# A change to a kernel

A Trainium2 kernel in raw Bass. Each change is traced through the code before it is run; then its result is given, and at the end why.

## The inputs

The reference program's inputs, by name, type and shape:

~~~text
x: float32 [2500, 256]
src: int32 [40000]
dst: int32 [40000]
edge_weight: float32 [40000]
L0_gnn_W0: float32 [256, 256]
L0_gnn_al0: float32 [8, 32]
L0_gnn_ar0: float32 [8, 32]
L0_gnn_b0: float32 [256]
L0_gnn_W1: float32 [256, 256]
L0_gnn_al1: float32 [8, 32]
L0_gnn_ar1: float32 [8, 32]
L0_gnn_b1: float32 [256]
L2_gnn_wn0: float32 [256, 512]
L2_gnn_wr0: float32 [256, 512]
L2_gnn_b0: float32 [512]
L2_gnn_wn1: float32 [512, 256]
L2_gnn_wr1: float32 [512, 256]
L2_gnn_b1: float32 [256]
L2_gnn_wn2: float32 [256, 128]
L2_gnn_wr2: float32 [256, 128]
L2_gnn_b2: float32 [128]
L2_gnn_dw0: float32 [128, 256]
L2_gnn_db0: float32 [256]
L2_gnn_dw1: float32 [256, 512]
L2_gnn_db1: float32 [512]
L2_gnn_dw2: float32 [512, 256]
L2_gnn_db2: float32 [256]
L3_gnn_W: float32 [4, 256, 64]
L3_gnn_a: float32 [4, 1, 128]
~~~

## The kernel

This version passes the check below. Parts that the changes do not touch are left out, as marked.

~~~python
import concourse.bass as bass
from concourse import mybir
from contextlib import ExitStack
P = 128
N = 2500
E = 40000
D = 256
NT = (N + P - 1) // P
NP = NT * P
LAST = N - (NT - 1) * P
NCH = (E + P - 1) // P
NG = (NCH + P - 1) // P
CENTRE = NP // 2
FAR = 1.0e6
BIG = float(2 ** 60)
# ... lines 16 to 22 stand in the diff
    def __init__(self, eng, sem):
        self.eng, self.sem, self.base, self.n = eng, sem, 0, 0
    def __call__(self, ins):
        ins.then_inc(self.sem, 1)
        self.n += 1
        return ins
    def wait(self):
        self.eng.wait_ge(self.sem, self.base + self.n)
    def begin(self, i, per):
        self.start, self.per = self.base + self.n, per
# ... lines 33 to 36 left out
def build(nc, x, src, dst, ew, gat0, gat1, sage, dec, gat3, out):
    f32, f16, bf16, i32 = mybir.dt.float32, mybir.dt.float16, mybir.dt.bfloat16, mybir.dt.int32
    ALU, ACT, AX = mybir.AluOpType, mybir.ActivationFunctionType, mybir.AxisListType
    ds = bass.ds
    top = ExitStack()
    with top:
        def sb(name, shape, dt, ctx=top):
            return ctx.enter_context(nc.sbuf_tensor(name, shape, dt))
        names = [0]
        used = []
        class Phase(ExitStack):
            def sb(self, name, shape, dt):
                names[0] += 1
                return self.enter_context(nc.sbuf_tensor(f"{name}_{names[0]}", shape, dt))
# ... lines 51 to 53 left out
            def sem(self, name):
                names[0] += 1
                handle = nc.alloc_semaphore(f"{name}_{names[0]}")
                self.callback(lambda: used.append(handle))
                return handle
# ... lines 59 to 65 left out
        C = sb("C", [P, NT * NP], f16)
        HB = sb("HB", [P, NT * 264], f32)
        R = sb("R", [P, NT * 528], f32)
        Rh = R[:, :].bitcast(f16)
# ... lines 70 to 78 left out
        wd = nc.dram_tensor("wd", [D * D, 1], f32, kind="Internal").ap()
# ... lines 80 to 92 left out
        def hold(eng, sem, value):
            eng.wait_ge(sem, value)
            eng.sem_inc(dum, 1)
# ... lines 96 to 98 left out
        def rows_in(eng, dest, dram, sem):
            eng.dma_start(dest[:, 0:(NT - 1) * D].rearrange("p (t f) -> p t f", f=D),
                          dram[0:(NT - 1) * P, :].rearrange("(t p) f -> p t f", p=P)).then_inc(sem, 16)
            eng.dma_start(dest[0:LAST, (NT - 1) * D:NT * D], dram[(NT - 1) * P:N, :]).then_inc(sem, 16)
        with Phase() as ph:
# ... lines 104 to 119 left out
            s_xz, s_set, s_in, s_rf, s_t, s_ev, s_lohi, s_all, s_iota, s_z, s_st, s_v = (
                ph.sem(n) for n in ("xz", "set", "in", "rf", "t", "ev", "lohi", "all", "iota", "z", "st", "v"))
# ... lines 122 to 148 left out
            def _(sp):
                sp.wait_ge(s_set, 4)
                full = NCH - 1 - (NG - 1) * P
                for q, a in enumerate((src, dst, ew)):
# ... lines 153 to 157 left out
                    sp.dma_start(raw[q][full:full + 1, (NG - 1) * P:(NG - 1) * P + E - (NCH - 1) * P],
                                 a[(NCH - 1) * P:E].rearrange("(c j) -> c j", c=1)).then_inc(s_in, 16)
                sp.dma_start(wd.rearrange("(p c) a -> p (c a)", p=P), zero[:, :]).then_inc(s_st, 16)
# ... lines 161 to 271 left out
        with Phase() as ph:
# ... lines 273 to 280 left out
            s_c, s_oh, s_used, s_out, s_same, s_late, s_abs, s_kdone = (
                ph.sem(n) for n in ("c", "oh", "used", "out", "same", "late", "abs", "kd"))
            s_key = [ph.sem(f"key{w}") for w in range(2)]
            s_x = ph.sem("x")
# ... lines 285 to 291 left out
            def _(g):
# ... lines 293 to 299 left out
                with g.Fori(0, NT * DR // 2) as j:
                    for w in range(2):
# ... lines 302 to 304 left out
                        g.tensor_tensor(same[:, w, :, :], keyr[:, w, :, :],
                                        keyT[:, ds(i * 4, 4)].unsqueeze(2).to_broadcast([P, 4, P]),
                                        ALU.subtract).then_inc(s_same, 1)
# ... lines 308 to 321 left out
            def _(a):
                a.sem_inc(s_late, 8)
                a.sem_inc(s_kdone, 2)
                with a.Fori(0, NT // 2) as half:
                    for side in range(2):
# ... lines 327 to 340 left out
                        for b in SHARED + OWN:
                            dest = C[:, :].rearrange("p (s d) -> p s d", d=NP)[:, b * PERBANK:(b + 1) * PERBANK, ds(t * P, P)]
                            a.activation(dest, bank(b, side).rearrange("p (s d) -> p s d", d=P), ACT.Copy).then_inc(s_out, 1)
# ... lines 344 to 359 left out
            def _(pe):
                pe.sem_inc(s_used, 4)
                pe.sem_inc(s_out, NB + 1)
                with pe.Fori(0, NT // 2) as half:
                    for side in range(2):
# ... lines 365 to 367 left out
                        def four(i, opening):
                            for u in range(4):
                                pe.wait_ge(s_oh, (before + i) * 8 + u * 2 + 2)
                                for s in range(NT):
                                    b, q = divmod(s, PERBANK)
                                    first_ = opening and u == 0 and q == 0
                                    if first_ and b in [OWN[0]] + SHARED:
                                        pe.wait_ge(s_out, t * NB + 1 + (b in SHARED and 1 + SHARED.index(b)))
# ... lines 376 to 381 left out
        with Phase() as ph:
            s_w = ph.sem("w")
# ... lines 384 to 398 left out
        def norm_memory(ph):
            return {**{n: ph.sb(n, [P, w * NT], f32) for n, w in (("st", 6), ("mv", 2), ("sd", 1), ("nmr", 1))},
                    **{n: ph.sem(n) for n in ("s_add", "s_bn", "s_mv", "s_sd", "s_rs")}}
# ... lines 402 to 428 left out
        def attention(gat, nh, dh, split, norm, sgn, AB, scatter):
# ... lines 430 to 432 left out
            with Phase() as ph:
# ... lines 434 to 443 left out
                s_w, s_wx, s_xn, s_T, s_xT, s_M, s_out, s_v, s_rd = (
                    ph.sem(n) for n in ("w", "wx", "xn", "T", "xT", "M", "out", "v", "rd"))
                block = ph.enter_context(nc.Block())
                @block.sync
                def _(sp):
# ... lines 449 to 461 left out
                    sp.dma_start(rowd[0:nh, :], rT[:, :]).then_inc(s_rd, 16)
                    sp.wait_ge(s_rd, 16)
                @block.vector
                def _(v):
                    ch = Chain(v, s_v)
                    v.wait_ge(s_w, 16 * (3 * nh if split else 3))
# ... lines 468 to 481 left out
                    def turned(t, u):
# ... lines 483 to 485 left out
                    def result(t, u):
                        hold(v, s_M, t + 3)
                        v.tensor_copy(AB[:, ds(t * 2 * nh, 2 * nh)], psH[u][:, D:W2]).then_inc(s_out, 1)
# ... lines 489 to 492 left out
                    def step(t, before, u):
                        turned(t, u)
                        result(before, 1 - u)
                    skewed(v, turned, step, result)
                @block.scalar
                def _(a):
                    if norm:
                        norm_scalar(a, m_)
                    with a.Fori(0, NT // 2) as i:
                        for u in range(2):
                            t = i * 2 + u
                            hold(a, s_T, t + 1)
                            if norm:
                                a.activation(xn[:, u, :], XB[:, ds(t * D, D)], ACT.Relu, bias=m_["nmr"][:, ds(t, 1)],
                                             scale=m_["sd"][:, ds(t, 1)]).then_inc(s_xn, 1)
                            else:
                                a.activation(xn[:, u, :], HB[:, ds(t * D, D)], ACT.Copy).then_inc(s_xn, 1)
                @block.tensor
                def _(pe):
                    pe.sem_inc(s_T, 2)
                    pe.sem_inc(s_M, 2)
# ... lines 514 to 520 left out
                    def product(t, u):
# ... lines 522 to 525 left out
                        for k in range(K):
                            m = pe.matmul(psR[u][:, :], Wx[:, k, D + nh:W2], xT[:, u, k * P:(k + 1) * P],
                                          start=k == 0, stop=k == K - 1)
                        m.then_inc(s_M, 1)
                    def step(t, before, u):
                        turn(t, u)
                        product(before, 1 - u)
                    skewed(pe, turn, step, product)
            cw = dh + 1
            S2 = nh * 2 * cw
            UV = Rh[:, 0:NT * 2 * S2].rearrange("p (t l c) -> p t l c", l=2, c=S2)
            VP = HB[:, :].bitcast(f16)[:, 0:NT * S2].rearrange("p (t l c) -> p t l c", l=2, c=S2 // 2)
            TH = NT * nh
            heads = Phase()
            with heads as hp:
# ... lines 541 to 546 stand in the diff
                    tt2 = ph.sb("tt2", [P, TH], f32)
                    top1, most = ph.sb("top1", [P, nh + 1], f32), ph.sb("most", [P, nh + 1], f32)
                    kap = ph.sb("kap", [P, 1], f32)
                    F = ph.sb("F", [P, 2, S2], f32)
                    s_vp, s_v, s_top, s_all, s_e, s_ex, s_fac, s_F, s_FV, s_hi, s_lo = (
                        ph.sem(n) for n in ("vp", "v", "top", "all", "e", "ex", "fac", "F", "FV", "hi", "lo"))
                    block = ph.enter_context(nc.Block())
                    th = lambda q: q[:, :].rearrange("p (t h) -> p t h", h=nh)
                    cv, rv = ABv[:, :, 0:nh], ABv[:, :, nh:2 * nh]
                    def side(eng, t, u, w, q, s_done):
                        Fv = F[:, u, :].rearrange("p (h w c) -> p h w c", w=2, c=cw)
                        Ht = HB[:, ds(t * D, D)].rearrange("p (h d) -> p h d", d=dh)
                        qt = q[:, ds(t * nh, nh)].unsqueeze(2)
                        hold(eng, s_lo, t + 1)
                        eng.tensor_tensor(Fv[:, :, w, 0:dh], Ht, qt.to_broadcast([P, nh, dh]), ALU.mult).then_inc(s_done, 1)
                        eng.tensor_copy(Fv[:, :, w, dh:cw], qt).then_inc(s_done, 1)
                    @block.gpsimd
                    def _(g):
# ... lines 565 to 567 left out
                        with g.Fori(0, NT // 2) as i:
                            for u in range(2):
                                side(g, i * 2 + u, u, 1, V, s_FV)
                    @block.vector
                    def _(v):
                        ch = Chain(v, s_v)
                        ch(v.tensor_scalar(th(XC), cv, float(sgn), None, ALU.mult))
                        ch(v.tensor_scalar(th(cB), cv, BIG, None, ALU.mult))
                        if not split:
                            ch(v.tensor_scalar(th(cN), cv, -BIG, None, ALU.mult))
                        ch(v.tensor_reduce(top1[:, nh:nh + 1], hmax[:, :], AX.X, ALU.max))
                        ch.wait()
                        ch(v.tensor_scalar(XC[:, TH - nh:TH], XC[:, TH - nh:TH], padneg[:, 0:1], None, ALU.add))
                        ch.wait()
                        ch(v.tensor_reduce(top1[:, 0:nh], XC[:, :].rearrange("p (t h) -> p h t", h=nh), AX.X, ALU.max))
# ... lines 583 to 585 left out
                        A = most[:, 0:nh].unsqueeze(1).to_broadcast([P, NT, nh])
                        ch(v.tensor_tensor(th(XC), th(XC), A, ALU.subtract))
                        ch(v.tensor_tensor(th(tt), rv, A, ALU.add if sgn > 0 else ALU.subtract))
                        ch(v.tensor_scalar(kap[:, :], most[:, nh:nh + 1], 1.0, None, ALU.max))
# ... lines 590 to 595 left out
                            ch(v.tensor_scalar(tt2[:, :], tt[:, :], 1 - SLOPE, 0.0, ALU.mult, ALU.max))
                            ch.wait()
                            ch(v.tensor_scalar(tt[:, :], tt[:, :], -(1 - SLOPE), 0.0, ALU.mult, ALU.max))
                            ch.wait()
                            ch(v.tensor_scalar(tt2[:, :], tt2[:, :], 80.0, None, ALU.min))
                            ch(v.tensor_scalar(tt[:, :], tt[:, :], 80.0, None, ALU.min))
                        ch(v.reciprocal(kap[:, :], kap[:, :]))
                        ch.wait()
                        v.tensor_scalar(kap[:, :], kap[:, :], TOP * LO, None, ALU.mult).then_inc(s_e, 1)
                        v.wait_ge(s_ex, 4)
# ... lines 606 to 611 stand in the diff
                            hold(v, s_hi, t + 1)
                            v.scalar_tensor_tensor(UV[:, ds(t, 1), 1, :], UV[:, ds(t, 1), 0, :], -LO,
                                                   F[:, u, :].unsqueeze(1), ALU.mult, ALU.add).then_inc(s_lo, 1)
                        def step(t, before, u):
                            side(v, t, u, 0, U, s_F)
                            low(before, 1 - u)
                        skewed(v, lambda t, u: side(v, t, u, 0, U, s_F), step, low)
                    @block.scalar
                    def _(a):
                        a.wait_ge(s_e, 1)
                        a.activation(U[:, :], XC[:, :], ACT.Exp).then_inc(s_ex, 1)
                        a.activation(V[:, :], XC[:, :], ACT.Exp, scale=SLOPE).then_inc(s_ex, 1)
                        a.activation(F1[:, :], tt[:, :], ACT.Exp).then_inc(s_ex, 1)
                        a.activation(F2[:, :], tt2[:, :], ACT.Exp).then_inc(s_ex, 1)
                        def high(t, u):
                            hold(a, s_F, t * 2 + 2)
                            hold(a, s_FV, t * 2 + 2)
                            a.activation(UV[:, ds(t, 1), 0, :], F[:, u, :].unsqueeze(1), ACT.Copy,
                                         scale=1 / LO).then_inc(s_hi, 1)
                        def plain(t, u):
                            if not split:
                                hold(a, s_lo, t + 3)
                                uv = Rh[:, ds(t * 2 * S2, 2 * S2)].rearrange("p (l h w c) -> p l h w c", l=2, w=2, c=cw)
                                vp = HB[:, :].bitcast(f16)[:, ds(t * S2, S2)].rearrange("p (l h c) -> p l h c", l=2, c=cw)
                                a.activation(vp, uv[:, :, :, 1], ACT.Copy, scale=-1.0).then_inc(s_vp, 1)
                        def step(t, before, u):
# ... lines 638 to 643 stand in the diff
                RG = 10
                NB = (RG + 2) // 3
                SG = 4
                on_act = [[s for s in range(NT) if split or s % SG < SG - 1 or (p, s) in MORE_ON_ACT] for p in range(PARTS)]
                compared = lambda h, p, s: (h * sum(map(len, on_act)) + sum(map(len, on_act[:p])) +
                                            sum(q < s for q in on_act[p]))
                assert RG == TP * (2 if split else 1)
                with Phase() as ph:
                    rows = ph.sb("rows", [P, 2, W], f32)
                    Rm = ph.sb("Rm", [P, SG, W], bf16)
                    M = ph.sb("M", [P, SG, W], f16)
                    Mn = ph.sb("Mn", [P, SG, W], f16) if split else None
                    tl = ph.sb("tl", [P, RG, cw if split else 2 * cw], f32)
                    stash = None if split else ph.sb("stash", [P, TP, dh], f32)
                    q1 = ph.sb("q1", [P, TP, cw], f32)
                    rec = ph.sb("rec", [P, TP], f32)
                    if scatter:
                        wi, wv = ([ph.sb(f"{n}{w}", [P, 1], dt) for w in range(2)] for n, dt in (("wi", i32), ("wv", f32)))
                    XW = cw if split else 2 * cw
                    ps = [[ph.ps(f"ps{b}{j}", [P, 3 * 2 * XW]) for j in range(NB)] for b in range(2)]
                    s_row = [ph.sem(f"row{b}") for b in range(2)]
                    s_R, s_M, s_cut, s_P, s_E, s_tl, s_v, s_wc, s_wd = (
                        ph.sem(n) for n in ("R", "M", "cut", "P", "E", "tl", "v", "wc", "wd"))
                    block = ph.enter_context(nc.Block())
                    def region(b, r, l0=0, l1=2):
                        return ps[b][r // 3][:, (r % 3) * 2 * XW + l0 * XW:(r % 3) * 2 * XW + l1 * XW]
                    def banks(b, l):
                        for j in range(NB):
                            n = min(3, RG - 3 * j)
                            yield 3 * j, n, ps[b][j][:, 0:n * 2 * XW].rearrange("p (r l c) -> p r l c", l=2, c=XW)[:, :, l, :]
                    @block.sync
                    def _(sp):
                        with sp.Fori(0, nh) as h:
                            for p in range(PARTS):
                                sp.wait_ge(s_M, (h * PARTS + p) * NT + NT)
                                sp.dma_start(rows[:, p % 2, :], rowd[ds(h, 1), p * W:(p + 1) * W].to_broadcast([P, W])
                                             ).then_inc(s_row[p % 2], 16)
                    def landed(eng, h, p):
                        hold(eng, s_row[p % 2], (h * (PARTS // 2) + p // 2 + 1) * 16)
                    def parts_in_order(eng, steps, rest):
                        def body(h, opening):
                            for p in range(PARTS):
                                landed(eng, h, p)
                                steps(h, p, 0, SG)
                                before = (h, p - 1) if p else None if opening else (h - 1, PARTS - 1)
                                rest(h, p, before)
                        body(0, True)
                        return body
                    @block.scalar
                    def _(a):
                        def steps(h, p, s0, s1):
                            for s in range(s0, s1):
                                if s in on_act[p]:
                                    g = (h * PARTS + p) * NT + s
                                    hold(a, s_M, g + 1 + 2 * NT - SG)
                                    a.activation(Rm[:, s % SG, :], rows[:, p % 2, :], ACT.Relu,
                                                 bias=cB[:, ds(h + s * nh, 1)]).then_inc(s_R, 1)
                        def evacuate(h, p):
                            q = h * PARTS + p
                            hold(a, s_P, (q + 1) * NT + SG)
                            hold(a, s_E, q + 2)
                            for r, n, part in banks(p % 2, 1):
                                ins = a.activation(tl[:, r:r + n, :], part, ACT.Copy, scale=1 / LO)
                            ins.then_inc(s_tl, 1)
                        def rest(h, p, before):
                            if before:
                                evacuate(*before)
                            steps(h, p, SG, NT)
                        body = parts_in_order(a, steps, rest)
                        with a.Fori(1, nh) as h:
                            body(h, False)
                        evacuate(nh - 1, PARTS - 1)
                    @block.vector
                    def _(v):
                        v.sem_inc(s_M, 2 * NT)
                        v.sem_inc(s_E, 2)
                        ch = Chain(v, s_v)
# ... lines 721 to 726 stand in the diff
                            between = list(between)
                            for s in range(s0, s1):
                                g, u = (h * PARTS + p) * NT + s, s % SG
                                Cs = C[:, s * NP + p * W:s * NP + (p + 1) * W]
                                if s in on_act[p]:
                                    v.wait_ge(s_R, compared(h, p, s) + 1)
                                    v.wait_ge(s_P, g + 1)
                                    v.tensor_tensor(M[:, u, :], Rm[:, u, :], Cs, ALU.min).then_inc(s_cut if split else s_M, 1)
                                else:
                                    v.wait_ge(s_P, g + 1)
                                    v.scalar_tensor_tensor(M[:, u, :], rows[:, p % 2, :], cN[:, ds(h + s * nh, 1)], Cs,
                                                           ALU.is_gt, ALU.mult).then_inc(s_M, 1)
                                if split and s:
                                    low_part(g - 1, s - 1, p)
                                if between:
                                    between.pop(0)()
                            if split and s1 == NT:
                                low_part(g, s, p)
                            assert not between
                        def evacuation(h, p):
                            q = h * PARTS + p
                            factor = lambda Fq: Fq[:, :].rearrange("p (t h) -> p t h", h=nh)[
                                :, p * TP:(p + 1) * TP, ds(h, 1)].to_broadcast([P, TP, cw])
                            xu, xv = (tl[:, 0:TP, :], tl[:, TP:2 * TP, :]) if split else (tl[:, :, 0:cw], tl[:, :, cw:2 * cw])
                            room = HB[:, 0:NT * nh * cw] if split else R[:, :]
                            room = room.rearrange("p (t c) -> p t c", t=NT)
                            held = not split and p == 0
                            o = stash[:, :, :] if held else room[:, p * TP:(p + 1) * TP, ds(h * cw, dh)]
                            def add():
                                hold(v, s_tl, q + 1)
                                for r, n, part in banks(p % 2, 0):
                                    ch(v.tensor_tensor(tl[:, r:r + n, :], part, tl[:, r:r + n, :], ALU.add))
                            def scale():
# ... lines 760 to 762 left out
                            def both():
                                ch.wait()
                                v.tensor_tensor(q1[:, :, :], q1[:, :, :], xv, ALU.add).then_inc(s_E, 1)
                            def weight():
                                hold(v, s_E, q + 3)
# ... lines 768 to 771 left out
                            def mean():
                                ch.wait()
                                ch(v.tensor_tensor(o, q1[:, :, 0:dh], rec[:, :].unsqueeze(2).to_broadcast([P, TP, dh]),
                                                   ALU.mult))
                            def unstash():
                                ch.wait()
                                ch(v.tensor_copy(room[:, 0:TP, ds(h * cw, dh)], stash[:, :, :]))
                            stages = [add, scale, both, weight, inverse, mean]
                            return stages, [unstash] if not split and p == 1 else []
                        def rest(h, p, before):
                            stages, last = evacuation(*before) if before else ([], [])
                            steps(h, p, SG, NT, stages + last)
                        body = parts_in_order(v, steps, rest)
                        with v.Fori(1, nh) as h:
                            ch.begin(h - 1, PARTS * (NB + 5) + (0 if split else 1))
                            body(h, False)
                            ch.end(nh - 1)
                        stages, last = evacuation(nh - 1, PARTS - 1)
                        for stage in stages + last:
                            stage()
                    @block.tensor
                    def _(pe):
                        pe.sem_inc(s_P, SG)
                        with pe.Fori(0, nh) as h:
                            for p in range(PARTS):
                                q = h * PARTS + p
                                hold(pe, s_E, q + 1)
                                for s in range(NT):
                                    pe.wait_ge(s_M, q * NT + s + 1 + 2 * NT)
                                    for r in range(RG):
                                        first = s == 0 and r % 3 == 0
                                        side = r // TP if split else 0
                                        lhsT = (M, Mn)[side][:, s % SG, (r % TP) * P:(r % TP + 1) * P]
# ... lines 805 to 810 stand in the diff
                                                          VP[:, s, :, ds(h * cw, cw)], start=False, stop=True,
                                                          skip_group_check=True)
                                    m.then_inc(s_P, 1)
                    if scatter:
                        @block.gpsimd
                        def _(g):
                            lo = g.value_load(table[0:1, 3 * NT:3 * NT + 1], min_val=0, max_val=NCH - 1)
                            n = g.value_load(table[0:1, 3 * NT + 1:3 * NT + 2], min_val=1, max_val=(NCH + 3) // 4)
                            def write(i, w, c, opening):
                                g.tensor_copy(wi[w][:, :], widx[:, ds(c, 1)]).then_inc(s_wc, 1)
                                g.tensor_copy(wv[w][:, :], ewT[:, ds(c, 1)]).then_inc(s_wc, 1)
                                if not opening:
                                    hold(g, s_wd, i * 16)
                                hold(g, s_wc, i * 2 + 2)
                                g.indirect_dma_start(out=wd[:, :], out_offset=bass.IndirectOffsetOnAxis(ap=wi[w][:, :], axis=0),
                                                     in_=wv[w][:, :], in_offset=None, bounds_check=D * D - 1,
                                                     oob_is_err=False).then_inc(s_wd, 16)
# ... lines 828 to 832 left out
                            hold(g, s_wd, n * 64)
        def elu(source, dest, bias_dram, nh, twice, around=None, residual=None):
            cw = D // nh + 1
# ... lines 836 to 838 left out
            with Phase() as ph:
                bias = ph.sb("bias", [P, D], f32)
                e = ph.sb("e", [P, 2, BW], f32)
                s_b, s_v, s_in, s_e, s_ee, s_o = (ph.sem(n) for n in ("b", "v", "in", "e", "ee", "o"))
# ... lines 843 to 850 left out
                if around:
                    around(ph, block, s_in, lambda i: (s_o, order.index((i, rounds - 1)) + 1))
                @block.vector
                def _(v):
                    if bias_dram is not None:
                        v.wait_ge(s_b, 16)
                    def take(n):
# ... lines 858 to 869 left out
                        else:
                            v.wait_ge(s_o, order.index((i, 0)) + 1)
# ... lines 872 to 874 left out
                    def finish(n):
# ... lines 876 to 878 left out
                        if more:
                            v.wait_ge(residual[1], 16)
                            v.scalar_tensor_tensor(y(i), y(i), 0.0, residual[0][:, i * BW:(i + 1) * BW], ALU.max,
                                                   ALU.add).then_inc(s_v, 1)
                        else:
                            v.tensor_scalar(y(i), y(i), 0.0, -1.0, ALU.max, ALU.add).then_inc(s_v, 1)
                        v.wait_ge(s_ee, n + 1)
                        v.wait_ge(s_v, n + 1)
# ... lines 887 to 903 left out
        def load_residual(ph, block, read, done):
            s_z, s_in = ph.sem("z"), ph.sem("rows")
# ... lines 906 to 918 left out
        with Phase() as ph:
# ... lines 920 to 924 left out
            s_w, s_xn, s_T, s_xT, s_M, s_out = (ph.sem(n) for n in ("w", "xn", "T", "xT", "M", "out"))
            block = ph.enter_context(nc.Block())
            @block.sync
            def _(sp):
                sp.dma_start(Wl[:, :, :], wd.rearrange("(k p c) a -> p k (c a)", p=P, c=D)).then_inc(s_w, 16)
            @block.vector
            def _(v):
# ... lines 932 to 934 left out
                def turned(t, u):
# ... lines 936 to 946 left out
            def _(a):
                norm_scalar(a, m_)
                with a.Fori(0, NT // 2) as i:
                    for u in range(2):
                        t = i * 2 + u
                        hold(a, s_T, t + 1)
                        a.activation(xn[:, u, :], XB[:, ds(t * D, D)], ACT.Relu, bias=m_["nmr"][:, ds(t, 1)],
                                     scale=m_["sd"][:, ds(t, 1)]).then_inc(s_xn, 1)
            @block.tensor
            def _(pe):
                pe.sem_inc(s_T, 2)
                pe.sem_inc(s_M, 2)
# ... lines 959 to 965 left out
                def product(t, u):
# ... lines 967 to 970 left out
                    m.then_inc(s_M, 1)
# ... lines 972 to 981 left out
        scale_ = sg.sb("scale", [P, 1], f32)
        rdk = sg.sb("rdk", [P, NT], f32)
        def parts(w, source, scaled):
            SPv = SP[:, 0:NT * 2 * w].rearrange("p (t l c) -> p t l c", l=2, c=w)
            with Phase() as ph:
                PU = 4
                L = ph.sb("L", [P, PU, w], f32)
                lsc = ph.sb("lsc", [P, 1], f32)
                mx, mxa = ph.sb("mx", [P, 1], f32), ph.sb("mxa", [P, 1], f32)
                s_v, s_m, s_a, s_s, s_h, s_L, s_lo = (ph.sem(n) for n in ("v", "m", "a", "s", "h", "L", "lo"))
# ... lines 992 to 998 left out
                def _(v):
# ... lines 1000 to 1015 left out
                    v.sem_inc(s_lo, 1)
                    with v.Fori(0, NT // PU) as i:
# ... lines 1018 to 1022 left out
                        for u in range(PU):
                            t = i * PU + u
                            hold(v, s_h, t + 1)
                            v.scalar_tensor_tensor(SPv[:, ds(t, 1), 1, :], SPv[:, ds(t, 1), 0, :], -LO,
                                                   L[:, u, :].unsqueeze(1), ALU.mult, ALU.add).then_inc(s_lo, 1)
                @block.scalar
                def _(a):
                    a.wait_ge(s_s, 1)
                    with a.Fori(0, NT // PU) as i:
                        for u in range(PU):
                            t = i * PU + u
                            a.activation(SPv[:, ds(t, 1), 0, :], source[:, ds(t * w, w)].unsqueeze(1), ACT.Copy,
                                         scale=scale_[:, 0:1]).then_inc(s_h, 1)
            return SPv
        def neighbours(pe, psA, SPv, t, s0, s1, psD=None, ones=None):
# ... lines 1038 to 1043 left out
        with Phase() as ph:
            m_ = norm_memory(ph)
            s_x, s_n = ph.sem("x"), ph.sem("n")
# ... lines 1047 to 1055 left out
            def _(a):
                norm_scalar(a, m_)
                for t in range(NT):
                    a.activation(HB[:, t * D:(t + 1) * D], XB[:, t * D:(t + 1) * D], ACT.Relu, bias=m_["nmr"][:, t:t + 1],
                                 scale=m_["sd"][:, t:t + 1]).then_inc(s_n, 1)
# ... lines 1061 to 1063 left out
        with Phase() as ph:
# ... lines 1065 to 1069 left out
            tl = ph.sb("tl", [P, 2, D], f32)
# ... lines 1071 to 1078 left out
            s_c, s_w, s_A, s_tl, s_own, s_mean, s_T, s_xT, s_1, s_hT, s_O, s_out, s_v = (
                ph.sem(n) for n in ("c", "w", "A", "tl", "own", "mean", "T", "xT", "1", "hT", "O", "out", "v"))
# ... lines 1081 to 1141 left out
            def _(a):
                a.sem_inc(s_T, 2)
                a.sem_inc(s_O, 2)
                def own(t, u):
                    hold(a, s_T, t + 1)
                    a.activation(xs[:, u, D:2 * D], HB[:, ds(t * D, D)], ACT.Copy).then_inc(s_own, 1)
                def low(t, u):
                    hold(a, s_mean, t + 1)
                    hold(a, s_A, t + 1)
                    a.activation(tl[:, u, :], psA[u][:, D:2 * D], ACT.Copy, scale=1 / LO).then_inc(s_tl, 1)
                def copies(t, u):
                    hold(a, s_T, t + 3)
                    a.activation(xT[:, u, :], psT[:, :], ACT.Copy).then_inc(s_xT, 1)
# ... lines 1155 to 1169 left out
            def _(v):
                v.sem_inc(s_mean, 2)
                v.sem_inc(s_out, 2)
                def mean(t, u):
                    hold(v, s_tl, t + 1)
                    hold(v, s_xT, t + 1)
                    v.tensor_scalar(rdeg[:, ds(t, 1)], psD[u][:, :], 1.0, None, ALU.max).then_inc(s_v, 1)
                    v.tensor_tensor(xs[:, u, 0:D], psA[u][:, 0:D], tl[:, u, :], ALU.add).then_inc(s_v, 1)
                    hold(v, s_v, t * 4 + 2)
                    v.reciprocal(rdeg[:, ds(t, 1)], rdeg[:, ds(t, 1)]).then_inc(s_v, 1)
                    hold(v, s_v, t * 4 + 3)
                    v.tensor_scalar(xs[:, u, 0:D], xs[:, u, 0:D], rdeg[:, ds(t, 1)], 16 / TOP, ALU.mult, ALU.mult).then_inc(s_mean, 1)
                    v.sem_inc(s_v, 1)
# ... lines 1183 to 1195 left out
        with Phase() as ph:
            W2 = ph.sb("W2", [P, K, 2 * H2], f32)
            b2r = ph.sb("b2r", [P, H2], f32)
            tl = ph.sb("tl", [P, 2, D], f32)
# ... lines 1200 to 1204 left out
            s_w, s_A, s_tl, s_x, s_T, s_xT, s_O, s_out, s_v = (
                ph.sem(n) for n in ("w", "A", "tl", "x", "T", "xT", "O", "out", "v"))
# ... lines 1207 to 1246 left out
            def _(a):
                a.sem_inc(s_O, 2)
                def low(t, u):
                    hold(a, s_x, t + 1)
                    hold(a, s_A, t + 1)
                    a.activation(tl[:, u, :], psA[u][:, D:2 * D], ACT.Copy, scale=1 / LO).then_inc(s_tl, 1)
                def copy(t, u):
                    hold(a, s_T, t + 1)
                    hold(a, s_O, t + 1)
                    a.activation(xT[:, u, :], psT[u][:, :], ACT.Copy).then_inc(s_xT, 1)
# ... lines 1257 to 1261 left out
            def _(v):
                v.sem_inc(s_x, 2)
                v.sem_inc(s_out, 4)
                def layer(t, u):
                    hold(v, s_tl, t + 1)
                    hold(v, s_xT, t + 1)
                    v.tensor_tensor(xs[:, u, :], psA[u][:, 0:D], tl[:, u, :], ALU.add).then_inc(s_v, 1)
                    hold(v, s_v, t * 2 + 1)
                    v.scalar_tensor_tensor(xs[:, u, :], xs[:, u, :], rdk[:, ds(t, 1)], HB[:, ds(t * D, D)],
                                           ALU.mult, ALU.add).then_inc(s_v, 1)
# ... lines 1272 to 1286 left out
        with Phase() as ph:
# ... lines 1288 to 1292 left out
            tl = ph.sb("tl", [P, 2, H2], f32)
# ... lines 1294 to 1304 left out
            s_w, s_A, s_tl, s_x, s_T, s_xT, s_0, s_h0, s_1, s_h1, s_O, s_out, s_v, s_y = (
                ph.sem(n) for n in ("w", "A", "tl", "x", "T", "xT", "0", "h0", "1", "h1", "O", "out", "v", "y"))
            s_xr = [ph.sem(f"xr{u}") for u in range(2)]
# ... lines 1308 to 1383 left out
            def _(a):
# ... lines 1385 to 1387 left out
                def low(t, u):
                    hold(a, s_x, t + 1)
                    hold(a, s_A, t + 1)
                    a.activation(tl[:, u, :], psA[u][:, H2:2 * H2], ACT.Copy, scale=1 / LO).then_inc(s_tl, 1)
                def copy(t, u):
                    hold(a, s_T, t + 1)
                    hold(a, s_0, t + 1)
                    a.activation(xT[:, u, :], psT[:, :], ACT.Copy).then_inc(s_xT, 1)
# ... lines 1396 to 1419 left out
            def _(v):
                v.sem_inc(s_x, 2)
                v.sem_inc(s_out, 2)
                def layer(t, u):
                    hold(v, s_tl, t + 1)
                    hold(v, s_xT, t + 1)
                    v.tensor_tensor(xs[:, u, :], psA[u][:, 0:H2], tl[:, u, :], ALU.add).then_inc(s_v, 1)
                    hold(v, s_v, t * 2 + 1)
                    v.scalar_tensor_tensor(xs[:, u, :], xs[:, u, :], rdk[:, ds(t, 1)], HB[:, ds(t * D, H2)],
                                           ALU.mult, ALU.add).then_inc(s_v, 1)
# ... lines 1430 to 1447 left out
        with Phase() as ph:
# ... lines 1449 to 1451 left out
            s_t, s_u, s_l, s_m, s_st = (ph.sem(n) for n in ("t", "u", "l", "m", "st"))
# ... lines 1453 to 1472 left out
            def _(a):
                for n, (i, j0, j1) in enumerate(groups):
                    a.wait_ge(s_t, n + 1)
                    k = 1 if j0 == i else 0
                    if j1 - j0 > k:
                        a.activation(Cv[:, j0 + k:j1, i * P:(i + 1) * P],
                                     psU[n % 4][:, k * P:(j1 - j0) * P].rearrange("p (s d) -> p s d", d=P),
                                     ACT.Copy).then_inc(s_u, 1)
# ... lines 1481 to 1490 left out
        with Phase() as last:
            xr = last.sb("xr", [P, NT * D], f32)
            s_xr, s_res = last.sem("xr"), last.sem("res")
# ... lines 1494 to 1524 left out
~~~

## The check

Each version is built for the chip and then run in the instruction-level simulator with its race detector on. The run must end, and the outputs must be finite and agree with the reference within bounds. A version can fail by a data race, a semaphore race, a deadlock, NaN or inf, wrong values, a read of memory that it has not written, or a refusal by the build. The simulator fills memory that was never written with NaN and refuses most reads of bytes that still belong to an earlier tile.

## Change 1, to the kernel above

~~~diff
--- before.py
+++ after.py
@@ -16,7 +16,7 @@
 LO = 2048.0
 TOP = 32768.0
 SLOPE = 0.2
-MORE_ON_ACT = {(1, 11)}
+MORE_ON_ACT = {(0, 7), (1, 11)}
 EPS = 1e-5
 OOB = 1 << 20
 class Chain:
@@ -541,6 +541,8 @@
                 cB = hp.sb("cB", [P, TH], f32)
                 cN = None if split else hp.sb("cN", [P, TH], f32)
                 F1, F2 = hp.sb("F1", [P, TH], f32), hp.sb("F2", [P, TH], f32)
+                TURNED = [t for t in range(NT) if not split or t % 5 in (1, 3)]
+                VS = hp.sb("VS", [P, len(TURNED), 2, S2 // 2], f16) if split else None
                 with Phase() as ph:
                     U, V = ph.sb("U", [P, TH], f32), ph.sb("V", [P, TH], f32)
                     XC, tt = ph.sb("XC", [P, TH], f32), ph.sb("tt", [P, TH], f32)
@@ -606,6 +608,10 @@
                         ch(v.tensor_scalar(U[:, :], U[:, :], kap[:, 0:1], None, ALU.mult))
                         ch(v.tensor_scalar(V[:, :], V[:, :], kap[:, 0:1], 1.0 if split else -1.0, ALU.mult, ALU.mult))
                         ch.wait()
+                        if split:
+                            turned = V[:, :].rearrange("p (a b h) -> p a b h", b=5, h=nh)[:, :, 1:4:2, :]
+                            ch(v.tensor_scalar(turned, turned, -1.0, None, ALU.mult))
+                            ch.wait()
                         v.sem_inc(s_lo, 2)
                         v.sem_inc(s_fac, 1)
                         def low(t, u):
@@ -638,6 +644,12 @@
                             high(t, u)
                             plain(before, 1 - u)
                         skewed(a, high, step, plain)
+                        if split:
+                            a.wait_ge(s_lo, NT + 2)
+                            uv = UV.rearrange("p t l (h w c) -> p t l h w c", w=2, c=cw)
+                            for n, t in enumerate(TURNED):
+                                a.activation(VS[:, n].rearrange("p l (h c) -> p l h c", c=cw), uv[:, t, :, :, 1], ACT.Copy,
+                                             scale=-1.0).then_inc(s_vp, 1)
                 PARTS = 4 if split else 2
                 TP = NT // PARTS
                 W = TP * P
@@ -721,6 +733,9 @@
                         def low_part(g, s, p):
                             u = s % SG
                             v.wait_ge(s_cut, g + 1)
+                            if s in TURNED:
+                                v.sem_inc(s_M, 1)
+                                return
                             Cs = C[:, s * NP + p * W:s * NP + (p + 1) * W]
                             v.tensor_tensor(Mn[:, u, :], Cs, M[:, u, :], ALU.subtract).then_inc(s_M, 1)
                         def steps(h, p, s0, s1, between=()):
@@ -805,6 +820,10 @@
                                         rhs = UV[:, s, :, ds(h * (2 * cw) + side * cw, XW)]
                                         m = pe.matmul(region(p % 2, r), lhsT, rhs, start=first, stop=True,
                                                       skip_group_check=True)
+                                        if split and side and s in TURNED:
+                                            m = pe.matmul(region(p % 2, r), C[:, s * NP + p * W + (r % TP) * P:][:, 0:P],
+                                                          VS[:, TURNED.index(s), :, ds(h * cw, cw)], start=False, stop=True,
+                                                          skip_group_check=True)
                                         if not split:
                                             both = region(p % 2, r).rearrange("p (l c) -> p l c", l=2)
                                             m = pe.matmul(both[:, :, cw:2 * cw], C[:, s * NP + p * W + r * P:][:, 0:P],
~~~

### Trace

1. The diff in order.
 - `MORE_ON_ACT` gains (0, 7). This changes `on_act`, `compared`, `s_R` counts and Rm slot 3 in the unsplit layer.
 - `TURNED` and `VS` (f16, split only) are added in `heads`.
 - `turned` negates part of V in place.
 - ScalarE fills VS after `s_lo` reaches NT + 2.
 - `low_part` returns early for turned s with a bare `v.sem_inc(s_M, 1)`, so Mn is not written.
 - TensorE adds a matmul of C by VS for side 1 of turned s, into the same PSUM region.

2. Shapes. `assert RG == TP * (2 if split else 1)` holds with PARTS 4, TP 5 and RG 10 when split, and 2, 10, 10 otherwise. One bank holds 3 * 2 * XW fp32 ≤ 512. That fits dh = 64, nh = 4, cw = 65, S2 = 520 when split, and dh = 32, nh = 8, cw = 33, S2 = 528 otherwise. In the split layer TURNED is [1, 3, 6, 8, 11, 13, 16, 18], 8 entries. VS is 8 * 2 * 260 * 2 = 8320 bytes per partition.

3. Does VS fit? The printed split buffers in the head loop are rows 5120, Rm 5120, M 5120, Mn 5120, tl 2600, q1 1300, rec 20, or 24400 bytes; VS brings this to 32720. The unsplit layer takes rows 10240, Rm 10240, M 10240, tl 2640, stash 1280, q1 1320, rec 40, or 36000. It also holds cN and wider cB, F1 and F2. The split peak therefore stays below the already fitting unsplit one over the printed buffers. Buffers on left-out lines cannot be added.

4. (0, 7) in the unsplit layer. At s = 7, u = 3, ScalarE holds for `s_M` ≥ g + 1 + 40 - 4 = 44 at g = 7, which means the M of g = 3 is done. VectorE waits for `compared(h, p, s) + 1`. Both sides take the count from `on_act`, so s_R counts 6 entries for s = 0, 1, 2, 4, 5, 6 and then the seventh for s = 7. Rm[3] in part 0 has no other reader. In part 1, s = 11 waits on s_M ≥ g - 3 + 40, past this use. The min with C of a BIG-scaled Relu gives the same mask as the `is_gt` form. This place is sound.

5. The negation of V. [P, 80] viewed as (a=4, b=5, h=4), sliced 1:4:2, gives tiles with t % 5 of 1 and 3, the same set as TURNED. `ch.wait()` stands before and after it, so the in-place read follows the kap scaling and `s_fac` follows the negation. GpSimd's start wait is on left-out lines.

6. VS. `a.wait_ge(s_lo, NT + 2)` is 22, which is the initial 2 plus 20 `low` increments. By then both l halves of every tile are written. The source `uv[:, t, :, :, 1]` is [P, 2, 4, 65] f16 and the destination is the same shape. UV holds -V for turned t, so VS holds +V. The operands are SBUF on ScalarE and are legal. TensorE reads VS in a later phase; the end-of-block barrier code is not printed.

7. The algebra intended for side 1 is (C - M)·V. For turned s this becomes M·(-V) + C·V. The added matmul supplies C·VS = C·V, with start=False in the same region and after the first matmul, so it accumulates. The first term must therefore take M as its stationary operand.

8. Which operand does it take? The line above the hunk is untouched: `lhsT = (M, Mn)[side][:, s % SG, ...]`. For side 1 it selects Mn whether s is turned or not. Who writes Mn? Only `v.tensor_tensor(Mn[:, u, :], Cs, M[:, u, :], ALU.subtract)`, which the early `return` skips for turned s.

9. First trips, split, h = 0, p = 0:
 - s = 0: Mn[0] is written and TensorE reads it once s_M ≥ 41.
 - s = 1: `low_part(1, 1, 0)` waits s_cut ≥ 2, raises s_M and returns. TensorE passes s_M ≥ 42 and at r = 5, side 1, reads Mn[:, 1, 0:128].
 No instruction has yet written slot 1 of this Mn; the first write is s = 5 (5 % 4 = 1). Mn is a fresh tile, so its bytes are either never written or left by an earlier tile. The read happens on every schedule.

10. Middle and last trips. At s = 6, slot 2 holds Mn of s = 2. At s = 18, slot 2 holds Mn of s = 14. Even without the first-trip refusal, the term would be Mn(s-4)·(-V), which is wrong.

11. The bare increment. VectorE issues M[1], Mn[0], M[2], then waits s_cut ≥ 2, which M[1] alone meets, then runs `sem_inc(s_M, 1)`. Is Mn[0] finished by then? s_P ≥ 3 is met by the initial 4 and s_R says nothing of Mn. The Trainium skill's PSUM page says a sequencer-only increment waits for earlier instructions to be dispatched, not completed. The 41st count could then come from this increment while Mn[0] is in flight. This is a possible semaphore race. Whether it is reported depends on how the simulator orders a standalone increment behind earlier VectorE completions, which is not printed.

12. Slot reuse. The write of M[u] at g waits s_P ≥ g + 1. The added matmul becomes the `m` carrying `then_inc(s_P, 1)` only if it is last in the r loop, which it is for turned s (r = 9). TensorE matmuls complete in order, so the reuse is covered.

13. Weighing. The certain fault is TensorE's read of Mn slot 1 at s = 1 of the first split head and part, with no writer before it. The forecast is a refusal for reading unwritten or another tile's bytes. The rival is the semaphore race of step 11, which would be met slightly earlier if the detector flags it. NaN or wrong values would follow if the stale read were let through.

Verdict before the run: it reads memory that it has not written, or goes out of bounds (chance of passing: 3 in 100).

### Result

The version failed with a semaphore race.

~~~text
SemaphoreRace: Activation (I-17103) waits for semaphore $107 M_466 >= 41, which can be met by DVE (I-17990) (incremented it to 41) and also by DVE (I-17995) (incremented it to 42): on hardware the wait may pass after either.
~~~

## Trying a fix

Step 11 found it: ScalarE at g = 4 waits M_466 >= 41; I-17990 is Mn[0]'s subtract, I-17995 the bare `v.sem_inc(s_M, 1)`. VectorE must first wait for the g earlier completions. Step 8's Mn read, still hidden, needs M as `lhsT` for turned s.

~~~diff
--- before.py
+++ after.py
@@ -735,4 +735,5 @@
                             v.wait_ge(s_cut, g + 1)
                             if s in TURNED:
+                                v.wait_ge(s_M, g + 2 * NT)
                                 v.sem_inc(s_M, 1)
                                 return
@@ -817,5 +818,5 @@
                                         first = s == 0 and r % 3 == 0
                                         side = r // TP if split else 0
-                                        lhsT = (M, Mn)[side][:, s % SG, (r % TP) * P:(r % TP + 1) * P]
+                                        lhsT = (M, Mn)[side and s not in TURNED][:, s % SG, (r % TP) * P:(r % TP + 1) * P]
                                         rhs = UV[:, s, :, ds(h * (2 * cw) + side * cw, XW)]
                                         m = pe.matmul(region(p % 2, r), lhsT, rhs, start=first, stop=True,
~~~

At g = 1 the new wait asks for 41, which only Mn[0] supplies, so the bare increment to 42 is ordered after it. It waits only on earlier VectorE work, so it adds no deadlock. Every turned s follows an unturned one. With M as stationary operand, side 1 sums M·(-V) + C·V, and no unwritten Mn slot is read. No buffer grows. The remaining risks are fp32 cancellation against the bounds and left-out lines. Chance of passing: 88 in 100.

The patched version passed the check.

The pass confirms the order: the bare increment now follows the completion of Mn[s - 1], so the patch cures the race (the patched version was not run on a chip). At the new wait VectorE issues nothing further until that subtract ends. The `lhsT` hunk was needed by the code, but no run tested it alone or showed the unwritten read it removes. The whole change is kept.

## Why change 1 failed

The rule is in the Trainium skill's PSUM page: a sequencer instruction waits only for dispatch, so its increment, without a wait that covers the earlier instructions or an explicit drain before it, does not signal completion. Before the change, each split count of `s_M` after the initial 40 came from the completion of an Mn subtract on VectorE's in-order queue. The bare increment at s = 1 is ordered neither after ScalarE's wait for 41 nor after the completion of Mn[0] that the wait counted.

ScalarE's reuse of Rm[0] was safe, since `s_cut` already proved M[0] done. TensorE's wait at s = 0 guards its read of Mn[0], so a chip could read it half written (not run).

The trace in hindsight. Step 11 found the right pair of increments and cited the right rule, then left it at "Whether it is reported depends on how the simulator orders a standalone increment". The check names a semaphore race as a failure, and step 11 had already shown that only `s_cut` ≥ 2 stands before the bare increment. It did not name ScalarE's wait at g = 4. The count that it says "M[1] alone meets" takes M[0] as well, though it still says nothing of Mn[0].

Step 13 then ranked the unwritten read first as "certain". TensorE's own wait at s = 0 is already ambiguous, before the read at s = 1.

Steps 8 and 9 still describe a real second fault in the code: at s = 1 of the first part `(M, Mn)[side]` selects a slot of Mn that no instruction has written. But step 9's line for s = 0 takes `s_M` ≥ 41 as proof that Mn[0] is written, which it no longer was. The first run stopped without showing it, and the patched version selects M for a turned s. The byte sums of step 3 recount correctly, apart from the small scatter tiles it leaves out, but cover only the head loop, not the earlier phase where VS is also held.

To carry over. When a bare `sem_inc` raises a semaphore that also counts completions, check whether an earlier counted instruction can still be in flight at that point, and test every wait at the lower count, not only the consumer of the skipped result. For such a wait the bare increment is safe when it is ordered after the wait, or after the increments that the wait counted.
